# A change to a kernel

A Trainium2 kernel in raw Bass. Each change is traced through the code before it is run; then its result is given, and at the end why.

## The inputs

From the reference program:

~~~python
kernel_name = 'mk_metaformer_d1_conv_nhwc768_r2_e43b19'
~~~

The reference program's inputs, by name, type and shape:

~~~text
x: float32 [4, 32, 32, 384]
L0_conv_in_proj_w: float32 [384, 384]
L0_conv_conv_w: float32 [192, 1, 3, 3]
L0_conv_conv_b: float32 [192]
L0_conv_x_proj_w: float32 [4, 56, 192]
L0_conv_dt_projs_w: float32 [4, 192, 24]
L0_conv_dt_projs_b: float32 [4, 192]
L0_conv_A_logs: float32 [768, 16]
L0_conv_Ds: float32 [768]
L0_conv_out_norm_g: float32 [192]
L0_conv_out_norm_b: float32 [192]
L0_conv_out_proj_w: float32 [384, 192]
L0_ffn_Wg: float32 [8, 384]
L0_ffn_bg: float32 [8]
L0_ffn_W1: float32 [8, 469, 384]
L0_ffn_W2: float32 [8, 469, 384]
L0_ffn_W3: float32 [8, 384, 469]
~~~

## The kernel

This version passes the check below. Parts that the changes do not touch are left out, as marked.

~~~python
from contextlib import ExitStack
import concourse.bass as bass
from concourse import mybir
F32 = mybir.dt.float32
BF16 = mybir.dt.bfloat16
I32 = mybir.dt.int32
U32 = mybir.dt.uint32
ALU = mybir.AluOpType
ACT = mybir.ActivationFunctionType
AX_X = mybir.AxisListType.X
P = 128
NB, HH, WW, DM = 4, 32, 32, 384
L = HH * WW
DI, NS, R, ND = 192, 16, 24, 4
PAIRS = NB // 2
CG = 3
KC = DM // P
TT = L // P
HALF = 512
NE, F = 8, 469
# ... lines 21 to 26 left out
KORDER = (0, 2, 1, 3)
PREP = (2, 3, 0, 1)
ROW = DM + 3
MEAN, RSTD, NUM = DM, DM + 1, DM + 2
MAX_LOG = 80.5
F_LAST = F - (FC - 1) * P
def build(nc, x, w_in, conv_w, conv_b, w_xd, w_dt, bias_row, a_log, d_skip, ln_g, ln_b, w_out,
          w_gate, b_gate, w1, w2, w3, sel, ident_d, half_ones, tri_d, out):
    ctx = ExitStack()
    with ctx:
# ... lines 37 to 40 left out
        def sems(*ns):
            return [sem(n) for n in ns]
# ... lines 43 to 46 left out
        ident = sb("ident", [P, P])
# ... lines 48 to 51 left out
        one = sb("one", [P, 1])
        small = sb("small", [P, 16, 6])
        mv = sb("mv", [P, 16, 2])
        rstd = sb("rstd", [P, 16])
        gate = sb("gate", [P, TILES, NE])
        wg = sb("wg", [P, KC, NE])
# ... lines 58 to 60 left out
        ARENA = 51700
        arena = sb("arena", [P, ARENA])
# ... lines 63 to 68 left out
        GL = CG * L
        g3 = lambda ap: ap.rearrange("p (j l) -> p j l", j=CG)
        X = [carve(GL) for _ in range(U)]
        dA = [carve(GL) for _ in range(2)]
        delta, du = [None] * 2, [None] * 2
# ... lines 74 to 76 left out
        post_at = top[0]
# ... lines 78 to 86 left out
        wout = carve(CG * DM).rearrange("p (j m) -> p j m", j=CG)
# ... lines 88 to 90 left out
        dsk = carve(ND * CG).rearrange("p (k j) -> p k j", k=ND)
# ... lines 92 to 94 left out
        X3, dA3, delta3, du3 = ([g3(t) for t in ts_] for ts_ in (X, dA, delta, du))
        xc3, y3 = g3(xc), g3(y)
        xin = [X[b].rearrange("p (t c) -> p t c", t=TT) for b in range(2)]
        xnT = [dA[b].rearrange("p (k l) -> p k l", k=KC) for b in range(2)]
        padf = arena[:, 2 * GL:2 * GL + CG * PW * PW]
        pad = padf.rearrange("p (j h w) -> p j h w", j=CG, h=PW)
        acc3 = delta3[0]
        win = du[0][:, 0:KC * DM].rearrange("p (k m) -> p k m", k=KC)
        zs = arena[:, 10 * GL:11 * GL]
        zs3 = g3(zs)
# ... lines 105 to 110 stand in the diff
                 for i in range(2)]
        wxd = y[:, 0:CG * ND * P].rearrange("p (k j m) -> p k j m", k=ND, j=CG)
# ... lines 113 to 119 stand in the diff
        z2 = xc
        tn = [arena[:, xc_at + i * DM:xc_at + (i + 1) * DM] for i in range(4)]
        tnT = [arena[:, xc_at + (4 + i) * DM:xc_at + (5 + i) * DM].rearrange("p (k m) -> p k m", k=KC)
               for i in range(2)]
        top[0] = 0
        W1 = carve(KC * NE * F).rearrange("p (k n) -> p k n", k=KC)
        W2 = carve(KC * NE * F).rearrange("p (k n) -> p k n", k=KC)
        W3 = carve(FC * NE * DM).rearrange("p (k n) -> p k n", k=FC)
        assert top[0] <= post_at
        top[0] = trow0_at
        trow0f = carve(2 * TT * ROW)
        trow0 = trow0f.rearrange("p (t c) -> p t c", t=2 * TT)
# ... lines 132 to 140 left out
        base = carve(NE)
# ... lines 142 to 147 left out
        xsT = [carve(KC * P).rearrange("p (k m) -> p k m", k=KC) for _ in range(2)]
        act1 = [carve(F) for _ in range(2)]
        hid = [carve(F) for _ in range(2)]
        hidT = [carve(FC * P).rearrange("p (k m) -> p k m", k=FC) for _ in range(2)]
        yo = [carve(DM) for _ in range(2)]
        pad_row = sb("pad_row", [P, ROW])
        gap = sb("gap", [P, 4])
        psum = ctx.enter_context(nc.psum_tensor("psum", [P, 8, HALF], F32))
        bank = [psum[:, i, :] for i in range(8)]
        Y3 = psum[:, 0:6, :].rearrange("p (j h) n -> p j (h n)", j=CG)
        V3 = [psum[:, 2 + 2 * j:4 + 2 * j, :].rearrange("p h n -> p (h n)") for j in range(CG)]
        s_const, s_consts2, s_padrow, s_setup, s_vset, s_alog = sems(
            "const_loaded", "late_const_loaded", "pad_row_ready", "setup_done", "dve_setup", "a_log_clamped")
        s_x = sems("x_loaded_0", "x_loaded_1")
# ... lines 162 to 170 stand in the diff
        s_bcps, s_bc, s_dA, s_dbu, s_scan, s_hc, s_xfree = sems(
            "bc_in_psum", "bc_ready", "dA_ready", "dbu_ready", "scan_done", "hc_ready", "x_slot_free")
        s_yrow, s_skip, s_ysum, s_mean, s_yc, s_sq, s_var2, s_std2, s_yn, s_yg, s_zld, s_yz = sems(
            "y_row_taken", "skip_added", "y_summed", "mean_in_psum", "yc_ready", "sq_ready", "var_in_psum",
            "std2_ready", "yn_ready", "yg_ready", "z_loaded", "yz_ready")
        s_xr = sems("x_again_0", "x_again_1")
        s_ops, s_t, s_tv, s_ts, s_cols, s_num, s_tn, s_tTps, s_tT, s_gps, s_gate, s_tst = sems(
            "out_in_psum", "t_ready", "t_var_ready", "t_std_ready", "row_columns", "row_numbers", "tn_ready",
            "tnT_in_psum", "tnT_ready", "gate_in_psum", "gate_ready", "t_stored")
        s_vch, s_ach, s_gch = sems("dve_chain", "act_chain", "pool_chain")
        s_wl, s_t0, s_hot, s_cum, s_slot, s_scat, s_zf = sems(
# ... lines 182 to 184 left out
        s_yst = sems("y_tile_stored_0", "y_tile_stored_1")
        s_gap, s_xnn, s_eTps, s_eT, s_h, s_sil, s_hid, s_hTps, s_hT, s_yps, s_yo = sems(
            "gap_written", "tile_normed", "xsT_in_psum", "xsT_ready", "hidden_in_psum", "silu_ready", "hidden_ready",
# ... lines 188 to 193 stand in the diff
        @block.sync
        def _(sp):
            def load_x(p):
# ... lines 197 to 200 left out
            sp.dma_start(ident[:, :], ident_d).then_inc(s_const, 16)
            sp.dma_start(xin[1], x[1].rearrange("(t q) c -> q t c", q=P)).then_inc(s_x[1], 16)
            sp.dma_start(win, w_in).then_inc(s_win, 16)
            for dst, src in ((mean_w[:, :], half_ones), (tri[:, :], tri_d), (selw[0:96], sel), (A, a_log),
                             (cw, conv_w), (cb, conv_b), (brow, bias_row), (dsk, d_skip), (lng, ln_g),
                             (lnb, ln_b), (wout, w_out), (wg[:, :, :], w_gate),
                             (bg[:, :], b_gate.partition_broadcast(P))):
                sp.dma_start(dst, src).then_inc(s_const, 16)
            for p in range(PAIRS):
                if p:
                    sp.wait_ge(s_ops, 16 * p)
                sp.dma_start(wxd, w_xd).then_inc(s_wprep, 16)
                sp.dma_start(wdt[0:64], w_dt).then_inc(s_wprep, 16)
                sp.wait_ge(s_z, 6 * (p + 1))
                if p:
                    sp.wait_ge(s_zld, 16 * p)
                    sp.wait_ge(s_tst, 16)
                sp.dma_start(z_dram, zs).then_inc(s_zst, 16)
                def store_steps(i):
                    sp.wait_ge(s_du, ND * p + i + 1)
                    sp.dma_start(step_dram[i, 0], delta[i]).then_inc(s_stepst[i], 16)
                    sp.dma_start(step_dram[i, 1], du[i]).then_inc(s_stepst[i], 16)
                for i, kk in enumerate(PREP):
                    sp.wait_ge(s_split, ND * p + i + 1)
                    for r, part in enumerate(parts[i % 2]):
# ... lines 226 to 229 left out
                for i in range(2):
                    sp.wait_ge(s_scan, (ND * p + i + 1) * SN + C_SCAN)
                    sp.wait_ge(s_stepst[i], 32 * (p + 1))
                    sp.dma_start(delta[i], step_dram[i, 0]).then_inc(s_steps[i], 16)
# ... lines 234 to 253 stand in the diff
            sp.dma_start(trow0f, t_dram).then_inc(s_t0, 16)
            for k in range(KC):
                sp.dma_start(W2[:, k, :], w2[k]).then_inc(s_wl, 16)
# ... lines 257 to 259 left out
            def load_rows(n, slot_):
                sp.dma_start(xs[slot_], sorted_in[bass.ds(n * P, P), :]).then_inc(s_xs[slot_], 16)
# ... lines 262 to 268 left out
        def _(g):
            g.memset(pad_row[:, 0:NUM], 0.0).then_inc(s_gch, 1)
            g.iota(pad_row[:, NUM:NUM + 1].bitcast(I32), [[0, 1]], base=TOK, channel_multiplier=0).then_inc(s_gch, 1)
# ... lines 272 to 278 left out
                g.dma_start(sorted_in[n * P:(n + 1) * P, :], pad_row[:, :]).then_inc(s_zf, 16)
            for p in range(PAIRS):
                if p:
# ... lines 282 to 287 stand in the diff
                    c = ND * p + kk
                    with g.Fori(0, NS // U) as i:
                        for u in range(U):
                            n = i * U + u
                            g.wait_ge(s_bc, n * 4 + (c * 4 * NS + 4 + C_BC))
                            for j in range(CG):
# ... lines 294 to 302 stand in the diff
                    g.tensor_tensor(y3[:, j, :], y3[:, j, :], g3(z2)[:, j, :], ALU.mult).then_inc(s_yz, 1)
            g.iota(iota_n, [[1, NT]], base=0, channel_multiplier=0, allow_small_or_imprecise_dtypes=True)\
             .then_inc(s_gch, 1)
            g.iota(rev, [[-1, NE]], base=NE, channel_multiplier=0, allow_small_or_imprecise_dtypes=True)\
# ... lines 307 to 313 stand in the diff
            g.wait_ge(s_t0, 16)
            for t in range(2 * TT):
                g.indirect_dma_start(sorted_in, bass.IndirectOffsetOnAxis(slot_u[:, t:t + 1], 0),
                                     trow0[:, t, :], None).then_inc(s_scat, 16)
            def store_rows(n, slot_):
                g.wait_ge(s_gap, n + 1)
                g.wait_ge(s_yo, n + 1)
                g.tensor_tensor(gap[:, slot_:slot_ + 1], one[:, :], one[:, :], ALU.mult).then_inc(s_gap, 1)
                g.indirect_dma_start(out, bass.IndirectOffsetOnAxis(xs[slot_][:, NUM:NUM + 1].bitcast(U32), 0),
# ... lines 323 to 330 left out
        def _(a):
            count = [0]
            def own(ins):
                count[0] += 1
                ins.then_inc(s_ach, 1)
                a.wait_ge(s_ach, count[0])
            a.sem_inc(s_bc, C_BC)
            for p in range(PAIRS):
                a.wait_ge(s_var, p + 1)
                a.activation(rstd[:, :], rstd[:, :], ACT.Sqrt).then_inc(s_std, 1)
# ... lines 341 to 347 left out
                for q in range(6):
                    a.wait_ge(s_proj, p * 12 + 6 + q + 1)
                    j, h = q // 2, q % 2
                    a.activation(zs3[:, j, h * HALF:(h + 1) * HALF], bank[2 + q], ACT.Silu).then_inc(s_z, 1)
                if p:
                    a.wait_ge(s_gps, 16 * p)
                for j in range(CG):
                    a.wait_ge(s_conv, p * CG + j + 1)
                    a.activation(xcT3[:, j, :].rearrange("p (w h) -> p w h", w=WW),
                                 acc3[:, j, :].rearrange("p (h w) -> p w h", w=WW), ACT.Silu).then_inc(s_xc, 1)
                for j in range(CG):
                    a.activation(xc3[:, j, :], acc3[:, j, :], ACT.Silu).then_inc(s_xc, 1)
                a.preload_act_table_set("natural_log_exp_and_others")
                if p == 0:
                    a.wait_ge(s_alog, 1)
# ... lines 363 to 371 stand in the diff
                        a.wait_ge(s_stack[par], 96 * (2 * p + 1))
                    for h in range(2):
                        cs = slice(h * HALF, (h + 1) * HALF)
# ... lines 375 to 393 stand in the diff
                    a.wait_ge(s_hc, n * CG + (c * SN + CG - U * CG + C_HC))
                    for h in range(2):
                        for q, dst in enumerate((Bs[u], Cs[u])):
                            a.wait_ge(s_bcps, n * 4 + (c * 4 * NS + 2 * h + q + 1))
                            a.activation(dst[:, h * HALF:(h + 1) * HALF], bank[6 + q], ACT.Copy).then_inc(s_bc, 1)
                def exps(kk, n, u):
                    c = ND * p + kk
                    for j in range(CG):
                        a.wait_ge(s_scan, n * CG + (c * SN + j + 1 - 2 * CG + C_SCAN))
                        a.activation(dA3[u % 2][:, j, :], delta3[steps_of(kk)][:, j, :], ACT.Exp,
                                     scale=A[:, KORDER[kk], j, n:n + 1] if isinstance(n, int)
                                     else A[:, KORDER[kk], j, bass.ds(n, 1)]).then_inc(s_dA, 1)
                a.wait_ge(s_zst, 16 * (p + 1))
                a.wait_ge(s_du, ND * (p + 1))
                a.wait_ge(s_stack[0], 192 * (p + 1))
                a.wait_ge(s_stack[1], 192 * (p + 1))
                copies(0, 0, 0)
                for kk in range(ND):
                    if kk >= 2:
# ... lines 413 to 419 stand in the diff
                        copies(kk, u + 1, (u + 1) % U)
                    with a.Fori(1, NS // U - 1) as i:
                        for u in range(U):
                            exps(kk, i * U + u, u)
                            copies(kk, i * U + u + 1, (u + 1) % U)
                    for u in range(U):
                        n = NS - U + u
                        exps(kk, n, u)
                        if n + 1 < NS:
                            copies(kk, n + 1, (u + 1) % U)
                        elif kk + 1 < ND:
                            copies(kk + 1, 0, 0)
                for h in range(2):
                    cs = slice(h * HALF, (h + 1) * HALF)
                    a.wait_ge(s_yc, 2 * p + h + 1)
                    a.activation(sq3[:, :, cs], y3[:, :, cs], ACT.Square).then_inc(s_sq, 1)
                for h in range(2):
                    a.wait_ge(s_var2, 2 * p + h + 1)
                    a.activation(std[:, h * HALF:(h + 1) * HALF], bank[2 + h], ACT.Sqrt, bias=eps5[:, :])\
                     .then_inc(s_std2, 1)
                for j in range(CG):
# ... lines 441 to 462 stand in the diff
            a.preload_act_table(ACT.Silu)
            with a.Fori(0, NT // 2 - 1) as i:
                for u in range(2):
# ... lines 466 to 471 left out
        def _(v):
            count = [0]
            def own(ins):
                count[0] += 1
                ins.then_inc(s_vch, 1)
                v.wait_ge(s_vch, count[0])
            v.memset(eps5[:, :], 1e-5)
            v.memset(one[:, :], 1.0).then_inc(s_vset, 1)
            v.sem_inc(s_dbu, C_DBU)
            v.sem_inc(s_scan, C_SCAN)
            v.sem_inc(s_xfree, C_X)
            for p in range(PAIRS):
# ... lines 484 to 491 left out
                v.tensor_scalar(rstd[:, :], mv[:, :, 1], 1e-6, None, ALU.add).then_inc(s_var, 1)
                v.wait_ge(s_std, p + 1)
                own(v.reciprocal(rstd[:, :], rstd[:, :]))
                for b in range(2):
                    for t in range(TT):
                        q = b * TT + t
                        v.tensor_scalar(xin[b][:, t, :], xin[b][:, t, :], mv[:, q, 0:1], rstd[:, q:q + 1],
                                        ALU.subtract, ALU.mult).then_inc(s_xn, 1)
# ... lines 500 to 505 left out
                for q in range(6):
                    j, h = q // 2, q % 2
                    v.wait_ge(s_proj, p * 12 + q + 1)
                    v.tensor_copy(pad[:, j, 1 + 16 * h:17 + 16 * h, 1:1 + WW],
                                  bank[2 + q].rearrange("p (h w) -> p h w", w=WW)).then_inc(s_xh, 1)
                v.wait_ge(s_xh, p * 6 + 6)
                for t in range(9):
                    dy, dx = t // 3, t % 3
                    for j in range(CG):
                        src = pad[:, j, dy:dy + HH, dx:dx + WW]
                        dst = acc3[:, j, :].rearrange("p (h w) -> p h w", w=WW)
                        if t == 0:
                            ins = v.tensor_scalar(dst, src, cw[:, j, 0:1], cb[:, j:j + 1], ALU.mult, ALU.add)
                        else:
                            ins = v.scalar_tensor_tensor(dst, src, cw[:, j, t:t + 1], dst, ALU.mult, ALU.add)
                        if t == 8:
                            ins.then_inc(s_conv, 1)
# ... lines 523 to 531 stand in the diff
                    if i >= 2:
                        v.wait_ge(s_stack[par], 96 * (2 * p + 1))
                    own(v.tensor_tensor(res[lo], xd[par][lo], hi, ALU.subtract))
# ... lines 535 to 549 stand in the diff
                    c = ND * p + kk
                    if kk < 2:
                        v.wait_ge(s_du, ND * (p + 1))
                    else:
                        v.wait_ge(s_steps[kk - 2], 32 * (p + 1))
                    step = -1 if KORDER[kk] >= 2 else 1
                    with v.Fori(0, NS // U) as i:
                        for u in range(U):
                            n = i * U + u
                            v.wait_ge(s_bc, n * 4 + (c * 4 * NS + 3 + C_BC))
                            v.wait_ge(s_xfree, n + (c * NS + 1 - U + C_X))
                            v.tensor_tensor(X3[u], du3[steps_of(kk)], Bs[u][:, None, :].to_broadcast([P, CG, L]),
                                            ALU.mult).then_inc(s_dbu, 1)
                            v.wait_ge(s_dbu, n + (c * NS + 1 + C_DBU))
# ... lines 564 to 569 left out
                for j in range(CG):
                    ins = v.scalar_tensor_tensor(y3[:, j, :], xc3[:, j, :], dsk[:, 0, j:j + 1], y3[:, j, :],
# ... lines 572 to 574 left out
                v.wait_ge(s_xfree, ND * NS * (p + 1) + C_X)
                for j in range(CG):
                    v.tensor_tensor(y3[:, j, :].rearrange("p (h w) -> p h w", w=WW),
                                    Y3[:, j, :].rearrange("p (w h) -> p h w", w=WW),
                                    y3[:, j, :].rearrange("p (h w) -> p h w", w=WW), ALU.add).then_inc(s_ysum, 1)
                for h in range(2):
                    cs = slice(h * HALF, (h + 1) * HALF)
                    v.wait_ge(s_mean, 2 * p + 2)
                    v.tensor_tensor(y3[:, :, cs], y3[:, :, cs],
                                    bank[h][:, None, :].to_broadcast([P, CG, HALF]), ALU.subtract)\
                     .then_inc(s_yc, 1)
                v.wait_ge(s_std2, 2 * p + 2)
                own(v.reciprocal(std, std))
# ... lines 588 to 618 stand in the diff
                                bg[:, None, :].to_broadcast([P, 2 * TT, NE]), ALU.add).then_inc(s_gate, 1)
            v.wait_ge(s_gate, PAIRS)
            v.wait_ge(s_gch, 4)
            E3 = [P, TILES, NE]
            bc = lambda ap: ap[:, None, :].to_broadcast(E3)
            own(v.tensor_reduce(best, gate[:, :, :], AX_X, ALU.max))
            own(v.tensor_tensor(hot, gate[:, :, :], best[:, :, None].to_broadcast(E3), ALU.is_equal))
            own(v.tensor_tensor(hot, hot, bc(rev), ALU.mult))
            own(v.tensor_reduce(best, hot, AX_X, ALU.max))
            v.tensor_tensor(hot, bc(rev), best[:, :, None].to_broadcast(E3), ALU.is_equal).then_inc(s_hot, 1)
            v.wait_ge(s_cum, 2)
            inside = bank[3][:, 0:TILES * NE].rearrange("p (t e) -> p t e", e=NE)
            totals = bank[4][:, 0:TILES * NE].rearrange("p (t e) -> p t e", e=NE)
            for e in range(NE):
# ... lines 633 to 645 left out
            own(v.tensor_reduce(slot, pre, AX_X, ALU.add))
            v.tensor_copy(slot_u[:, :], slot).then_inc(s_slot, 1)
            own(v.tensor_tensor(cmp, iota_n[:, :, None].to_broadcast([P, NT, NE]),
                                ends[:, None, :].to_broadcast([P, NT, NE]), ALU.is_ge))
            own(v.tensor_reduce(ef, cmp, AX_X, ALU.add))
            own(v.tensor_scalar(ef, ef, float(NE - 1), None, ALU.min))
            v.tensor_copy(expert_i[:, :], ef).then_inc(s_slot, 1)
            v.wait_ge(s_scat, 16 * TILES)
            def norm(n, k, f):
                v.wait_ge(s_xs[k], f * 16 + 16)
                if not (isinstance(n, int) and n < 2):
                    v.wait_ge(s_eTps, n - 1)
                v.tensor_scalar(xn[k % 2], xs[k][:, 0:DM], xs[k][:, MEAN:MEAN + 1], xs[k][:, RSTD:RSTD + 1],
                                ALU.subtract, ALU.mult).then_inc(s_xnn, 1)
# ... lines 660 to 665 stand in the diff
                v.wait_ge(s_hTps, n + 1)
                v.tensor_copy(hidT[u][:, 0:FC - 1, :],
                              bank[5][:, 0:(FC - 1) * P].rearrange("p (k m) -> p k m", k=FC - 1)).then_inc(s_hT, 1)
                v.tensor_copy(hidT[u][0:F_LAST, FC - 1, :], bank[5][0:F_LAST, (FC - 1) * P:FC * P])\
                 .then_inc(s_hT, 1)
            def y_out(n, k, stored):
                u = k % 2
                v.wait_ge(s_yps, n + 1)
                if stored is not None:
                    v.wait_ge(s_yst[u], stored * 16)
                v.tensor_tensor(yo[u], bank[6 + u][:, 0:DM], xs[k][:, 0:DM], ALU.add).then_inc(s_yo, 1)
# ... lines 677 to 697 left out
        def _(pe):
# ... lines 699 to 701 left out
            for p in range(PAIRS):
                if p:
                    pe.wait_ge(s_tT, 16 * p)
                for b in range(2):
                    for k in range(KC):
                        for h in range(2):
                            q = (b * KC + k) * 2 + h
                            pe.wait_ge(s_xn, p * 16 + b * TT + 4 * h + 4)
# ... lines 710 to 719 left out
                for g in range(12):
# ... lines 721 to 723 left out
                    for b in range(2):
                        for k in range(KC):
                            ins = pe.matmul(bank[2 + g % 6][64 * b:64 * b + 64, :],
                                            win[:, k, j * 64:(j + 1) * 64],
# ... lines 728 to 753 stand in the diff
                    c = ND * p + kk
                    for h in range(2):
                        for q, st in enumerate((stackB[kk], stackC[kk])):
                            pe.wait_ge(s_bc, n * 4 + (c * 4 * NS + 2 * h + q - 1 + C_BC))
                            lhs = selw[0:96, n, :] if isinstance(n, int) else \
                                selw[0:96, bass.ds(n, 1), :].rearrange("k o m -> k (o m)")
                            pe.matmul(bank[6 + q], lhs, st[0:96, h * HALF:(h + 1) * HALF],
                                      start=True, stop=True).then_inc(s_bcps, 1)
                def sums(kk, n, u, last=False):
                    c = ND * p + kk
                    for j in range(CG):
                        pe.wait_ge(s_hc, n * CG + (c * SN + j + 1 + C_HC))
                        for h in range(2):
                            ins = pe.matmul(Y3[:, j, h * HALF:(h + 1) * HALF], ident[:, :],
                                            X3[u][:, j, h * HALF:(h + 1) * HALF], start=False, stop=last,
                                            skip_group_check=True)
                    ins.then_inc(s_xfree, 1)
                def open_sums():
                    for j in range(CG):
                        for h in range(2):
                            pe.matmul(Y3[:, j, h * HALF:(h + 1) * HALF], zero_mm[0:96, :],
# ... lines 775 to 780 stand in the diff
                open_sums()
                spread(0, 0)
                spread(0, 1)
                for kk in range(ND):
# ... lines 785 to 787 left out
                    with pe.Fori(0, NS // U - 1) as i:
                        for u in range(U):
                            spread(kk, i * U + u + 2)
                            sums(kk, i * U + u, u)
                    for u in range(U):
# ... lines 793 to 803 stand in the diff
                        ins = pe.matmul(bank[h], mean_w[:, :], y3[:, j, h * HALF:(h + 1) * HALF],
                                        start=(j == 0), stop=(j == CG - 1))
                    ins.then_inc(s_mean, 1)
                for h in range(2):
                    pe.wait_ge(s_sq, 2 * p + h + 1)
                    for j in range(CG):
# ... lines 810 to 840 stand in the diff
            pe.matmul(bank[4][:, 0:TILES * NE], ones[:, :], hotf, start=True, stop=True).then_inc(s_cum, 1)
            pe.wait_ge(s_slot, 2)
            pe.wait_ge(s_scat, 16 * TILES)
            pe.wait_ge(s_wl, 16 * (2 * KC + FC))
            expert_reg = [pe.alloc_register("expert_even"), pe.alloc_register("expert_odd")]
            def fetch_expert(n, u):
                at = expert_i[0:1, n:n + 1] if isinstance(n, int) else expert_i[0:1, bass.ds(n, 1)]
                pe.reg_load(expert_reg[u], at)
            def expert(u):
                return pe.snap(expert_reg[u], min_val=0, max_val=NE - 1)
            def rows_T(n, u):
                pe.wait_ge(s_xnn, n + 1)
                if not (isinstance(n, int) and n == 0):
                    pe.wait_ge(s_eT, n)
# ... lines 855 to 868 stand in the diff
                if not (isinstance(n, int) and n == 0):
                    pe.wait_ge(s_hT, n * 2)
                for k in range(FC):
                    m = P if k < FC - 1 else F_LAST
                    ins = pe.transpose(bank[5][0:m, k * P:(k + 1) * P], hid[u][:, k * P:k * P + m], ident[:, :])
                ins.then_inc(s_hTps, 1)
            def down(n, u, e):
                pe.wait_ge(s_hT, n * 2 + 2)
                if not (isinstance(n, int) and n < 2):
                    pe.wait_ge(s_yo, n - 1)
                for k in range(FC):
                    m = P if k < FC - 1 else F_LAST
                    ins = pe.matmul(bank[6 + u][:, 0:DM], hidT[u][0:m, k, :], W3[0:m, k, bass.ds(e * DM, DM)],
                                    start=(k == 0), stop=(k == FC - 1))
# ... lines 883 to 899 stand in the diff
            with pe.Fori(0, (NT - 4) // 2) as i:
                tile_step(i * 2 + 3, 1)
                tile_step(i * 2 + 4, 0)
            tile_step(NT - 1, 1, more=False)
            hidden_T(NT - 1, 1)
            down(NT - 1, 1, expert(1))
def kernel(**inputs):
# ... lines 907 to 920 left out
    for k in range(ND):
        for j in range(CG):
            for b in range(2):
                rows = slice(64 * b, 64 * b + 64)
# ... lines 925 to 969 left out
~~~

## The check

Each version is built for the chip and then run in the instruction-level simulator with its race detector on. The run must end, and the outputs must be finite and agree with the reference within bounds. A version can fail by a data race, a semaphore race, a deadlock, NaN or inf, wrong values, a read of memory that it has not written, or a refusal by the build. The simulator fills memory that was never written with NaN and refuses most reads of bytes that still belong to an earlier tile.

## Change 1, to the kernel above

~~~diff
--- before.py
+++ after.py
@@ -105,6 +105,7 @@
         xcT, xcT3 = X[0], X3[0]
         E = [X[1], X[2]]
         one_e = X[3]
+        ln_e = arena[:, post_at:post_at + GL]
         xd = [dA[0][:, 0:L], dA[0][:, L:2 * L]]
         res = dA[0][:, 2 * L:3 * L]
         parts = [[dA[1][:, (3 * i + r) * (L // 2):(3 * i + r + 1) * (L // 2)].bitcast(BF16) for r in range(3)]
@@ -113,7 +114,8 @@
         wdt = y[:, CG * ND * P:2 * CG * ND * P].rearrange("p (k j m) -> p k j m", k=ND, j=CG)
         top[0] = post_at
         trow = carve(2 * TT * ROW).rearrange("p (t c) -> p t c", t=2 * TT)
-        sq = trow.rearrange("p t c -> p (t c)")[:, TT * ROW:TT * ROW + GL]
+        row_of = trow.rearrange("p (t b) c -> p t b c", b=2)
+        sq = du[1]
         sq3 = g3(sq)
         std = carve(L)
         trow0_at = top[0]
@@ -162,9 +164,9 @@
         s_var, s_std, s_xn, s_xTps, s_xT, s_win, s_proj, s_xh, s_z, s_zst, s_pad, s_conv, s_xc = sems(
             "var_ready", "std_ready", "xn_ready", "xT_in_psum", "xT_ready", "win_loaded", "proj_in_psum",
             "xh_ready", "z_ready", "z_stored", "pad_cleared", "conv_done", "xc_ready")
-        s_wprep, s_xdps, s_xd, s_hi, s_split, s_vps, s_e, s_ln, s_u, s_vread, s_delta, s_du = sems(
-            "prep_weights", "xd_in_psum", "xd_ready", "hi_ready", "split_ready", "dt_in_psum", "exp_ready",
-            "ln_ready", "one_plus_e_ready", "dt_read", "delta_ready", "du_ready")
+        s_wprep, s_xdps, s_xd, s_hi, s_split, s_vps, s_abs, s_e, s_ln, s_u, s_vread, s_relu, s_delta, s_du = sems(
+            "prep_weights", "xd_in_psum", "xd_ready", "hi_ready", "split_ready", "dt_in_psum", "abs_ready",
+            "exp_ready", "ln_ready", "one_plus_e_ready", "dt_read", "relu_ready", "delta_ready", "du_ready")
         s_stack = sems("stack_loaded_0", "stack_loaded_1")
         s_stepst = sems("step_stored_0", "step_stored_1")
         s_steps = sems("step_loaded_0", "step_loaded_1")
@@ -188,6 +190,7 @@
             "hiddenT_in_psum", "hiddenT_ready", "y_tile_in_psum", "y_tile_ready")
         C_BC, C_DBU, C_SCAN, C_HC, C_X = 2, U, 2 * CG, U * CG, U
         N_CONST = 17
+        GROUPS = 2 * TT // 4
         SN = CG * NS
         steps_of = lambda kk: kk % 2
         block = ctx.enter_context(nc.Block())
@@ -234,20 +237,20 @@
                     sp.dma_start(du[i], step_dram[i, 1]).then_inc(s_steps[i], 16)
                 sp.wait_ge(s_xfree, ND * NS * (p + 1) + C_X)
                 def x_again(b):
-                    sp.dma_start(trow[:, b * TT:(b + 1) * TT, 0:DM],
+                    sp.dma_start(row_of[:, :, b, 0:DM],
                                  x[2 * p + b].rearrange("(t q) c -> q t c", q=P)).then_inc(s_xr[b], 16)
                 x_again(0)
+                x_again(1)
                 sp.wait_ge(s_skip, p + 1)
                 sp.wait_ge(s_zst, 16 * (p + 1))
                 sp.dma_start(z2, z_dram).then_inc(s_zld, 16)
                 if p + 1 < PAIRS:
                     load_x(p + 1)
-                sp.wait_ge(s_var2, 2 * (p + 1))
-                x_again(1)
                 if p + 1 < PAIRS:
-                    sp.wait_ge(s_cols, p + 1)
+                    sp.wait_ge(s_cols, GROUPS * (p + 1))
                     sp.wait_ge(s_num, p + 1)
                     sp.dma_start(t_dram, trow.rearrange("q t c -> q (t c)")).then_inc(s_tst, 16)
+            sp.wait_ge(s_var2, 2 * PAIRS)
             for k in range(KC):
                 sp.dma_start(W1[:, k, :], w1[k]).then_inc(s_wl, 16)
             sp.wait_ge(s_gps, 16 * PAIRS)
@@ -282,6 +285,9 @@
                     g.memset(padf, 0.0).then_inc(s_pad, 1)
                 for i, kk in enumerate(PREP):
                     c = ND * p + i
+                    g.wait_ge(s_relu, c + 1)
+                    g.wait_ge(s_ln, c + 1)
+                    g.tensor_tensor(delta[i % 2], delta[i % 2], ln_e, ALU.add).then_inc(s_delta, 1)
                     g.wait_ge(s_delta, c + 1)
                     g.tensor_tensor(du[i % 2], delta[i % 2], xc if kk < 2 else xcT, ALU.mult).then_inc(s_du, 1)
                 for kk in range(ND):
@@ -294,9 +300,9 @@
                                 g.wait_ge(s_scan, n * CG + (c * SN + j + 1 + C_SCAN))
                                 g.tensor_tensor(X3[u][:, j, :], X3[u][:, j, :], Cs[u], ALU.mult)\
                                  .then_inc(s_hc, 1)
-                g.wait_ge(s_var2, 2 * (p + 1))
-                g.iota(trow[:, :, NUM].bitcast(I32), [[P, 2 * TT]], base=p * 2 * L, channel_multiplier=1)\
-                 .then_inc(s_num, 1)
+                g.wait_ge(s_xfree, ND * NS * (p + 1) + C_X)
+                g.iota(row_of[:, :, :, NUM].bitcast(I32), [[P, TT], [L, 2]], base=p * 2 * L,
+                       channel_multiplier=1).then_inc(s_num, 1)
                 g.wait_ge(s_zld, 16 * (p + 1))
                 for j in range(CG):
                     g.wait_ge(s_yg, CG * p + j + 1)
@@ -307,7 +313,7 @@
              .then_inc(s_gch, 1)
             g.wait_ge(s_zf, 16 * NT)
             g.wait_ge(s_slot, 1)
-            g.wait_ge(s_cols, PAIRS)
+            g.wait_ge(s_cols, GROUPS * PAIRS)
             for t in range(2 * TT, TILES):
                 g.indirect_dma_start(sorted_in, bass.IndirectOffsetOnAxis(slot_u[:, t:t + 1], 0),
                                      trow[:, t - 2 * TT, :], None).then_inc(s_scat, 16)
@@ -363,9 +369,8 @@
                     own(a.activation(A, A, ACT.Exp))
                     own(a.mul(A, A, -1.0))
                 a.wait_ge(s_xc, 6 * (p + 1))
-                for i, kk in enumerate(PREP):
-                    c = ND * p + i
-                    par = i % 2
+                def xd_out(i):
+                    c, par = ND * p + i, i % 2
                     if i >= 2:
                         a.wait_ge(s_vps, 3 * (c - 1))
                         a.wait_ge(s_split, c - 1)
@@ -375,19 +380,26 @@
                         a.wait_ge(s_xdps, 2 * c + h + 1)
                         a.activation(xd[par][:, cs], bank[h], ACT.Identity, bias=brow).then_inc(s_xd, 1)
                         a.activation(parts[par][0][64:128, cs], bank[h][64:128, :], ACT.Copy).then_inc(s_hi, 1)
+                xd_out(0)
+                if p:
+                    a.wait_ge(s_tst, 16)
+                for i in range(ND):
+                    c, par = ND * p + i, i % 2
                     if i >= 2:
-                        a.wait_ge(s_delta, c - 1)
-                        a.wait_ge(s_stepst[par], 32 * (p + 1))
+                        a.wait_ge(s_relu, c - 1)
                     for j in range(CG):
                         a.wait_ge(s_vps, 3 * c + j + 1)
-                        ins = a.activation(g3(E[par])[:, j, :], V3[j], ACT.Abs)
-                    own(ins)
+                        a.activation(g3(E[par])[:, j, :], V3[j], ACT.Abs).then_inc(s_abs, 1)
+                    if i + 1 < ND:
+                        xd_out(i + 1)
+                    a.wait_ge(s_abs, CG * (c + 1))
                     a.activation(E[par], E[par], ACT.Exp, scale=-1.0).then_inc(s_e, 1)
                     a.wait_ge(s_e, c + 1)
                     if i:
+                        a.wait_ge(s_relu, c)
                         a.wait_ge(s_delta, c)
                     a.activation(one_e, E[par], ACT.Identity, bias=one[:, :]).then_inc(s_u, 1)
-                    a.activation(delta[par], E[par], ACT.Ln, bias=one[:, :]).then_inc(s_ln, 1)
+                    a.activation(ln_e, E[par], ACT.Ln, bias=one[:, :]).then_inc(s_ln, 1)
                 def copies(kk, n, u):
                     c = ND * p + kk
                     a.wait_ge(s_dbu, n + (c * NS + 1 - U + C_DBU))
@@ -413,7 +425,7 @@
                         a.wait_ge(s_steps[kk - 2], 32 * (p + 1))
                     for u in range(U):
                         exps(kk, u, u)
-                        if kk == 2 and u == 0:
+                        if kk == 2 and u == 1:
                             a.wait_ge(s_xfree, (ND * p + 2) * NS + C_X)
                             for j in range(CG):
                                 a.activation(y3[:, j, :], Y3[:, j, :], ACT.Copy).then_inc(s_yrow, 1)
@@ -441,22 +453,25 @@
                     a.wait_ge(s_yn, CG * p + j + 1)
                     a.activation(y3[:, j, :], y3[:, j, :], ACT.Identity, bias=lnb[:, j:j + 1],
                                  scale=lng[:, j:j + 1]).then_inc(s_yg, 1)
-                a.wait_ge(s_tv, p + 1)
-                a.activation(rstd[:, :], rstd[:, :], ACT.Sqrt).then_inc(s_ts, 1)
-                for q in range(2 * TT):
-                    n = 16 * p + q
-                    a.wait_ge(s_tTps, n + 1)
-                    if q >= 2:
-                        a.wait_ge(s_gps, n - 1)
-                    a.activation(tnT[q % 2], bank[q % 2][:, 0:KC * P].rearrange("p (k m) -> p k m", k=KC),
-                                 ACT.Copy).then_inc(s_tT, 1)
+                for g in range(GROUPS + 1):
+                    if g < GROUPS:
+                        a.wait_ge(s_tv, GROUPS * p + g + 1)
+                        a.activation(rstd[:, 4 * g:4 * g + 4], rstd[:, 4 * g:4 * g + 4], ACT.Sqrt).then_inc(s_ts, 1)
+                    if g:
+                        for q in range(4 * g - 4, 4 * g):
+                            n = 16 * p + q
+                            a.wait_ge(s_tTps, n + 1)
+                            if q >= 2:
+                                a.wait_ge(s_gps, n - 1)
+                            a.activation(tnT[q % 2], bank[q % 2][:, 0:KC * P].rearrange("p (k m) -> p k m", k=KC),
+                                         ACT.Copy).then_inc(s_tT, 1)
             a.wait_ge(s_scat, 16 * TILES)
             def xsT_out(n, u):
                 a.wait_ge(s_eTps, n + 1)
                 a.activation(xsT[u], bank[0][:, 0:KC * P].rearrange("p (k m) -> p k m", k=KC), ACT.Copy)\
                  .then_inc(s_eT, 1)
             def silu(n, u):
-                a.wait_ge(s_h, n + 1)
+                a.wait_ge(s_h, n * 2 + 1)
                 a.activation(act1[u], bank[1 + u][:, 0:F], ACT.Silu).then_inc(s_sil, 1)
             xsT_out(0, 0)
             xsT_out(1, 1)
@@ -523,9 +538,8 @@
                     if t < 8:
                         own(ins)
                 lo = slice(64, 128)
-                for i, kk in enumerate(PREP):
-                    c = ND * p + i
-                    par = i % 2
+                def split(i):
+                    c, par = ND * p + i, i % 2
                     hi, mid, low = (t[lo] for t in parts[par])
                     v.wait_ge(s_xd, 2 * c + 2)
                     v.wait_ge(s_hi, 2 * c + 2)
@@ -535,15 +549,21 @@
                     own(v.tensor_copy(mid, res[lo]))
                     own(v.tensor_tensor(res[lo], res[lo], mid, ALU.subtract))
                     v.tensor_copy(low, res[lo]).then_inc(s_split, 1)
+                split(0)
+                v.wait_ge(s_xc, 6 * (p + 1))
+                for i in range(ND):
+                    c, par = ND * p + i, i % 2
+                    if i >= 2:
+                        v.wait_ge(s_stepst[par], 32 * (p + 1))
+                    for j in range(CG):
+                        v.wait_ge(s_vps, 3 * c + j + 1)
+                        v.tensor_scalar(delta3[par][:, j, :], V3[j], 0.0, None, ALU.max).then_inc(s_vread, 1)
+                    if i + 1 < ND:
+                        split(i + 1)
                     v.wait_ge(s_u, c + 1)
                     own(v.scalar_tensor_tensor(one_e, one_e, -1.0, E[par], ALU.add, ALU.subtract))
-                    v.wait_ge(s_ln, c + 1)
-                    for j in range(CG):
-                        ins = v.scalar_tensor_tensor(delta3[par][:, j, :], V3[j], 0.0, delta3[par][:, j, :],
-                                                     ALU.max, ALU.add)
-                        ins.then_inc(s_vread, 1)
                     v.wait_ge(s_vread, CG * (c + 1))
-                    v.tensor_tensor(delta[par], delta[par], one_e, ALU.subtract).then_inc(s_delta, 1)
+                    v.tensor_tensor(delta[par], delta[par], one_e, ALU.subtract).then_inc(s_relu, 1)
                 v.wait_ge(s_stack[0], 192 * (p + 1))
                 v.wait_ge(s_stack[1], 192 * (p + 1))
                 for kk in range(ND):
@@ -588,31 +608,36 @@
                 v.wait_ge(s_sq, 2 * p + 2)
                 for j in range(CG):
                     v.tensor_tensor(y3[:, j, :], y3[:, j, :], std, ALU.mult).then_inc(s_yn, 1)
-                for q in range(2 * TT + 1):
-                    if q < 2 * TT:
-                        if q % TT == 0:
-                            v.wait_ge(s_xr[q // TT], 16 * (p + 1))
-                        v.wait_ge(s_ops, 16 * p + q + 1)
-                        v.tensor_tensor(trow[:, q, 0:DM], bank[4 + q % 4][:, 0:DM], trow[:, q, 0:DM], ALU.add)\
-                         .then_inc(s_t, 1)
-                    if q:
-                        v.wait_ge(s_t, 16 * p + q)
-                        ins = v.bn_stats(small[:, q - 1, :], trow[:, q - 1, 0:DM])
-                own(ins)
-                for t in range(2 * TT):
-                    ins = v.bn_aggr(mv[:, t, :], small[:, t, :])
-                own(ins)
-                v.tensor_scalar(rstd[:, :], mv[:, :, 1], 1e-5, None, ALU.add).then_inc(s_tv, 1)
-                v.wait_ge(s_ts, p + 1)
-                own(v.reciprocal(rstd[:, :], rstd[:, :]))
-                v.tensor_copy(trow[:, :, MEAN], mv[:, :, 0])
-                v.tensor_copy(trow[:, :, RSTD], rstd[:, :]).then_inc(s_cols, 1)
+                for b in range(2):
+                    v.wait_ge(s_xr[b], 16 * (p + 1))
                 v.wait_ge(s_yz, CG * (p + 1))
-                for q in range(2 * TT):
-                    if q >= 4:
-                        v.wait_ge(s_tTps, 16 * p + q - 3)
-                    v.tensor_scalar(tn[q % 4], trow[:, q, 0:DM], mv[:, q, 0:1], rstd[:, q:q + 1],
-                                    ALU.subtract, ALU.mult).then_inc(s_tn, 1)
+                for g in range(GROUPS + 1):
+                    rows = range(4 * g, 4 * g + 4)
+                    if g < GROUPS:
+                        for q in rows:
+                            v.wait_ge(s_ops, 16 * p + q + 1)
+                            v.tensor_tensor(trow[:, q, 0:DM], bank[4 + q % 4][:, 0:DM], trow[:, q, 0:DM], ALU.add)\
+                             .then_inc(s_t, 1)
+                        for q in rows:
+                            v.wait_ge(s_t, 16 * p + q + 1)
+                            ins = v.bn_stats(small[:, q, :], trow[:, q, 0:DM])
+                        own(ins)
+                        for q in rows:
+                            ins = v.bn_aggr(mv[:, q, :], small[:, q, :])
+                        own(ins)
+                        v.tensor_scalar(rstd[:, 4 * g:4 * g + 4], mv[:, 4 * g:4 * g + 4, 1], 1e-5, None, ALU.add)\
+                         .then_inc(s_tv, 1)
+                    if g:
+                        before = slice(4 * g - 4, 4 * g)
+                        v.wait_ge(s_ts, GROUPS * p + g)
+                        own(v.reciprocal(rstd[:, before], rstd[:, before]))
+                        v.tensor_copy(trow[:, before, MEAN], mv[:, before, 0])
+                        v.tensor_copy(trow[:, before, RSTD], rstd[:, before]).then_inc(s_cols, 1)
+                        for q in range(4 * g - 4, 4 * g):
+                            if q >= 4:
+                                v.wait_ge(s_tTps, 16 * p + q - 3)
+                            v.tensor_scalar(tn[q % 4], trow[:, q, 0:DM], mv[:, q, 0:1], rstd[:, q:q + 1],
+                                            ALU.subtract, ALU.mult).then_inc(s_tn, 1)
                 v.wait_ge(s_gps, 16 * (p + 1))
                 v.tensor_tensor(gate[:, p * 2 * TT:(p + 1) * 2 * TT, :],
                                 bank[2][:, 0:2 * TT * NE].rearrange("p (t e) -> p t e", e=NE),
@@ -660,6 +685,7 @@
             def gated(n, k):
                 u = k % 2
                 v.wait_ge(s_sil, n + 1)
+                v.wait_ge(s_h, n * 2 + 2)
                 v.tensor_tensor(hid[u], act1[u], bank[3 + u][:, 0:F], ALU.mult).then_inc(s_hid, 1)
             def hidT_out(n, k):
                 u = k % 2
@@ -728,26 +754,30 @@
                                             xnT[b][:, k, h * HALF:(h + 1) * HALF], start=(k == 0), stop=(k == KC - 1))
                     ins.then_inc(s_proj, 1)
                 pe.wait_ge(s_wprep, 32 * (p + 1))
-                for i, kk in enumerate(PREP):
-                    k = KORDER[kk]
-                    c = ND * p + i
+                def xd_rows(i):
+                    kk, c = PREP[i], ND * p + i
                     src = xc3 if kk < 2 else xcT3
                     pe.wait_ge(s_xc, 6 * p + (6 if kk < 2 else 3))
                     if i:
                         pe.wait_ge(s_hi, 2 * c)
                     for h in range(2):
                         for j in range(CG):
-                            ins = pe.matmul(bank[h], wxd[:, k, j, :], src[:, j, h * HALF:(h + 1) * HALF],
+                            ins = pe.matmul(bank[h], wxd[:, KORDER[kk], j, :], src[:, j, h * HALF:(h + 1) * HALF],
                                             start=(j == 0), stop=(j == CG - 1))
                         ins.then_inc(s_xdps, 1)
-                    if i == 0:
-                        pe.wait_ge(s_z, 6 * (p + 1))
+                xd_rows(0)
+                pe.wait_ge(s_z, 6 * (p + 1))
+                for i in range(ND):
+                    c = ND * p + i
+                    if i + 1 < ND:
+                        xd_rows(i + 1)
                     pe.wait_ge(s_xd, 2 * c + 2)
                     for j in range(CG):
                         if i:
                             pe.wait_ge(s_vread, CG * (c - 1) + j + 1)
+                            pe.wait_ge(s_abs, CG * (c - 1) + j + 1)
                         for h in range(2):
-                            ins = pe.matmul(bank[2 + 2 * j + h], wdt[0:64, k, j, :],
+                            ins = pe.matmul(bank[2 + 2 * j + h], wdt[0:64, KORDER[PREP[i]], j, :],
                                             xd[i % 2][0:64, h * HALF:(h + 1) * HALF], start=True, stop=True)
                         ins.then_inc(s_vps, 1)
                 def spread(kk, n):
@@ -775,6 +805,7 @@
                                       selw[0:96, 0:HALF // P, :].rearrange("k n m -> k (n m)"),
                                       start=True, stop=False, skip_group_check=True)
                 pe.wait_ge(s_vread, CG * ND * (p + 1))
+                pe.wait_ge(s_abs, CG * ND * (p + 1))
                 pe.wait_ge(s_hi, 2 * ND * (p + 1))
                 pe.wait_ge(s_stack[0], 192 * (p + 1))
                 pe.wait_ge(s_stack[1], 192 * (p + 1))
@@ -793,11 +824,9 @@
                         n = NS - U + u
                         if n + 2 < NS:
                             spread(kk, n + 2)
-                        elif n + 2 == NS and kk + 1 < ND:
-                            spread(kk + 1, 0)
+                        elif kk + 1 < ND:
+                            spread(kk + 1, n + 2 - NS)
                         sums(kk, n, u, last=(kk % 2 == 1 and u == U - 1))
-                    if kk + 1 < ND:
-                        spread(kk + 1, 1)
                 pe.wait_ge(s_ysum, CG * (p + 1))
                 for h in range(2):
                     for j in range(CG):
@@ -810,31 +839,42 @@
                         ins = pe.matmul(bank[2 + h], mean_w[:, :], sq3[:, j, h * HALF:(h + 1) * HALF],
                                         start=(j == 0), stop=(j == CG - 1))
                     ins.then_inc(s_var2, 1)
+                def project(q):
+                    for w in range(2):
+                        if q >= 4:
+                            pe.wait_ge(s_t, p * 16 + q + w - 3)
+                    for j in range(CG):
+                        for b in range(2):
+                            ins = pe.matmul(bank[4 + (q + b) % 4][:, 0:DM],
+                                            y3[64 * b:64 * b + 64, j, q // 2 * P:(q // 2 + 1) * P],
+                                            wout[64 * b:64 * b + 64, j, :], start=(j == 0), stop=(j == CG - 1))
+                            if j == CG - 1:
+                                ins.then_inc(s_ops, 1)
+                def rows_to_channels(q):
+                    pe.wait_ge(s_tn, 16 * p + q + 1)
+                    if q >= 2:
+                        pe.wait_ge(s_tT, 16 * p + q - 1)
+                    for k in range(KC):
+                        ins = pe.transpose(bank[q % 2][:, k * P:(k + 1) * P], tn[q % 4][:, k * P:(k + 1) * P],
+                                           ident[:, :])
+                    ins.then_inc(s_tTps, 1)
+                def gates(q):
+                    pe.wait_ge(s_tT, 16 * p + q + 1)
+                    for k in range(KC):
+                        ins = pe.matmul(bank[2][:, q * NE:(q + 1) * NE], tnT[q % 2][:, k, :], wg[:, k, :],
+                                        start=(k == 0), stop=(k == KC - 1))
+                    ins.then_inc(s_gps, 1)
                 pe.wait_ge(s_yz, CG * (p + 1))
-                for q in range(2 * TT):
-                    b, t = q // TT, q % TT
-                    if q >= 4:
-                        pe.wait_ge(s_t, p * 16 + q - 3)
-                    for j in range(CG):
-                        ins = pe.matmul(bank[4 + q % 4][:, 0:DM], y3[64 * b:64 * b + 64, j, t * P:(t + 1) * P],
-                                        wout[64 * b:64 * b + 64, j, :], start=(j == 0), stop=(j == CG - 1))
-                    ins.then_inc(s_ops, 1)
-                for q in range(2 * TT + 1):
-                    if q < 2 * TT:
-                        pe.wait_ge(s_tn, 16 * p + q + 1)
-                        if q >= 2:
-                            pe.wait_ge(s_tT, 16 * p + q - 1)
-                        for k in range(KC):
-                            ins = pe.transpose(bank[q % 2][:, k * P:(k + 1) * P], tn[q % 4][:, k * P:(k + 1) * P],
-                                               ident[:, :])
-                        ins.then_inc(s_tTps, 1)
-                    if q >= 1:
-                        n = q - 1
-                        pe.wait_ge(s_tT, 16 * p + n + 1)
-                        for k in range(KC):
-                            ins = pe.matmul(bank[2][:, n * NE:(n + 1) * NE], tnT[n % 2][:, k, :], wg[:, k, :],
-                                            start=(k == 0), stop=(k == KC - 1))
-                        ins.then_inc(s_gps, 1)
+                for g in range(GROUPS + 1):
+                    if g < GROUPS:
+                        project(4 * g)
+                        project(4 * g + 2)
+                    if g:
+                        for q in range(4 * g - 4, 4 * g):
+                            rows_to_channels(q)
+                            if q:
+                                gates(q - 1)
+                gates(2 * TT - 1)
             pe.wait_ge(s_hot, 1)
             hotf = hot.rearrange("p t e -> p (t e)")
             pe.matmul(bank[3][:, 0:TILES * NE], tri[:, :], hotf, start=True, stop=True).then_inc(s_cum, 1)
@@ -855,14 +895,14 @@
                 for k in range(KC):
                     ins = pe.transpose(bank[0][:, k * P:(k + 1) * P], xn[u][:, k * P:(k + 1) * P], ident[:, :])
                 ins.then_inc(s_eTps, 1)
-            def hidden(n, u, e):
-                pe.wait_ge(s_eT, n + 1)
-                if not (isinstance(n, int) and n < 2):
-                    pe.wait_ge(s_hid, n - 1)
-                for w, bk in ((W1, bank[1 + u]), (W2, bank[3 + u])):
-                    for k in range(KC):
-                        ins = pe.matmul(bk[:, 0:F], xsT[u][:, k, :], w[:, k, bass.ds(e * F, F)],
-                                        start=(k == 0), stop=(k == KC - 1))
+            def hidden(w, bk, n, u, e):
+                if w is W1:
+                    pe.wait_ge(s_eT, n + 1)
+                    if not (isinstance(n, int) and n < 2):
+                        pe.wait_ge(s_hid, n - 1)
+                for k in range(KC):
+                    ins = pe.matmul(bk[:, 0:F], xsT[u][:, k, :], w[:, k, bass.ds(e * F, F)],
+                                    start=(k == 0), stop=(k == KC - 1))
                 ins.then_inc(s_h, 1)
             def hidden_T(n, u):
                 pe.wait_ge(s_hid, n + 1)
@@ -883,17 +923,18 @@
                 ins.then_inc(s_yps, 1)
             def tile_step(n, u, more=True):
                 e, e_before = expert(u), expert(1 - u)
-                hidden(n, u, e)
+                hidden(W1, bank[1 + u], n, u, e)
+                hidden_T(n - 1, 1 - u)
+                hidden(W2, bank[3 + u], n, u, e)
                 if more:
                     fetch_expert(n + 1, 1 - u)
-                hidden_T(n - 1, 1 - u)
-                if more:
                     rows_T(n + 1, 1 - u)
                 down(n - 1, 1 - u, e_before)
             fetch_expert(0, 0)
             rows_T(0, 0)
             rows_T(1, 1)
-            hidden(0, 0, expert(0))
+            hidden(W1, bank[1], 0, 0, expert(0))
+            hidden(W2, bank[3], 0, 0, expert(0))
             fetch_expert(1, 1)
             tile_step(1, 1)
             tile_step(2, 0)
~~~

### Trace

1. Hunks in order.
- Views: `ln_e = arena[:, post_at:post_at + GL]`, `row_of` (row q = 2t+b), and `sq` moved to `du[1]`.
- Semaphores: `s_abs`, `s_relu`, and `GROUPS = 4`.
- sync: both `x_again` loads early through `row_of`; `s_cols` counted by group; the `s_var2` wait moved before W1.
- Pool: adds `ln_e` into delta and increments `s_delta`; iota is reshaped and waits `s_xfree`; `s_cols` wait is 16.
- ACT: `xd_out` runs one ahead, Abs has its own counts, Ln goes to `ln_e`, the Y3 copy moves to u==1, Sqrt and tnT run in groups, and silu waits 2n+1.
- DVE: `split` runs one ahead, relu reads V3 early, the row stage is grouped, and `gated` waits `s_h` 2n+2.
- PE: `xd_rows` one ahead, `s_abs` waits, spread(kk+1,1) before the last sums, `project`/`rows_to_channels`/`gates`, and `hidden` split in two.

2. Where does `ln_e` lie? GL = 3072. W1+W2+W3 take 11256+11256+12288 = 34800 columns, asserted at or below `post_at`. `zs` ends at 11·GL = 33792, so `ln_e` misses it. `ln_e` is the first 3072 of trow's 6192 columns. trow is overwritten in pair 0, so no constant needed by pair 1 lies there. The carves after `post_at` are left out; whether a stack begins there cannot be read.

3. Does `ln_e` in pair 1 overwrite trow before its store has read it? ACT has `if p: a.wait_ge(s_tst, 16)` before the first Ln. DVE's last trow reads (tn rows 12 to 15) precede `s_tn` 16, then `s_tTps` 16, which ACT waited on in pair 0. Closed. `x_again` writes trow after `s_xfree`, long after Pool's last add, since ACT waits `s_du` before the copies.

4. `sq = du[1]`. Its last DVE read is in kk=3; Square waits `s_yc`, a later DVE result. PE reads it before `s_var2`. Pair 1 writes `du[1]` at item 1, after PE's projections. `load_x` is partly left out; `xin` is X[0] and X[1], and `win` is `du[0]`. W1 covers columns 0 to 11256, below 6·GL, so it cannot meet `du[1]`.

5. Delta stage, items 0 to 3, pair 0.
- PE: xd_rows(0), xd_rows(1) (`s_hi` 2), V(0) (`s_xd` 2), xd_rows(2) (`s_hi` 4), V(1) (`s_xd` 4, vread and abs 1..3).
- ACT: xd_out(0), Abs(0), xd_out(1), Exp, u, Ln; Abs(1), xd_out(2) (`s_vps` 3, `s_split` 1, `s_stack[0]` 96).
- DVE: split(0), relu(0), split(1), correction(0), relu(1), split(2).
Every wait has an earlier supplier. Item 2 on DVE waits `s_stepst[0]` 32. Could the left-out placement of `store_steps(0)` sit behind split(3)? Before the change ACT held item 2 on that same store and DVE's split(3) followed it, so a placement behind split(3) would already have hung. No cycle.

6. Overwrites in this stage. `E[par]` at item 2: ACT waits `s_relu` c-1 = 1, after DVE's item-0 read; its own Ln(0) finished before `s_delta` 1. `one_e`: ACT waits `s_relu` c, raised by the reader. `ln_e`: ACT waits `s_delta` c, raised by Pool's add. `delta[0]` at item 0 aliases `acc3`, read by ACT Silu; DVE waits `s_xc` 6. At item 2 `s_stepst[0]` covers Pool's read and the store. Pool's du write at item 2 waits `s_relu` 3, which follows DVE's store wait. PE overwrites V3[j] only after both `s_vread` and `s_abs`. All closed.

7. Arithmetic: max(x,0) − ((1+e)−1−e) + ln(1+e) is the former sum in another order. The correction is tiny, so only rounding changes.

8. Can ACT Abs and DVE max read one bank together? Both wait only `s_vps` 3c+j+1, and V3[j] is banks 2+2j and 3+2j. Nothing orders these reads, whereas formerly DVE waited `s_ln`. The Trainium skill, in PSUM — Partial Sum Buffer, says ACT and DVE reads of one bank and quadrant at the same time raise `PSUM_COLLISION` on silicon. This is a real chip hazard. The check is the simulator with a race detector; two reads leave no byte conflict, and no printed line shows that it counts read against read. This stays open as the main risk.

9. Scan boundary. At kk=1, n=15, PE runs spread(2,1) before sums(15). Its waits need three ACT copies of (2,0), which need Pool's hc of item 12, not sums(15). ACT at kk=2 does exps(2,0), copies(2,1), exps(2,1), then waits for all sums of kk=1. copies(2,1) draws on spread(2,1), already issued; exps(2,1) needs scan item 15, whose slot was freed by sums(11). PE's start of kk=2 is partly left out, but both spreads precede it. No cycle.

10. `row_of`: loads write rows 2t+b, shape [P,8,384]. Iota gives p·2048 + 128t + 1024b + partition, the right token. Gate columns and slots use the same q, and scatter follows NUM, so row order does not change the output.

11. Row stage. project(0) writes banks 4 and 5 from partition halves 0 and 64; project(2) writes 6 and 7. Parity fixes each bank to one half, so the two row tiles never share a bank. project(4) waits `s_t` 1 and 2; project(14) waits 11 and 12. `s_ops` rises 1, 2 in PE completion order.
Group trips: DVE g=0 raises tv 1. PE g=1 does rows 4..7, then transposes 0..3. DVE g=1 raises tv 2, waits ts 1, makes tn 0..3. ACT g=1 does Sqrt(1), then q 0..3; q=3 waits gps 2, supplied by gates(1). PE reaches project(8) after gates(2), needing tT 3. DVE g=4 waits tTps 9..12, given in PE g=3. PE g=4 finishes 12..15, and the trailing `gates(15)` makes gps 16. tn aliases z2, and DVE waits `s_yz` first. Closed.

12. Stores and totals: `s_cols` rises four times per pair, matching 4 and 8 (`GROUPS * PAIRS` = 8, correcting the 16 in step 1). Pool's iota in pair 1 waits `s_xfree`, which follows ACT's `s_tst` wait, so it cannot overtake the store.

13. Experts. W1(n) raises `s_h` to 2n+1 and W2(n) to 2n+2; silu and `gated` match. W1's wait `s_hid` n-1 frees banks 1+u, 3+u and act1[u]. W2(n) now follows hidden_T(n-1), needing gated(n-1) and hidT_out(n-2). down(n-2) precedes W1(n) and already waits for hidT_out(n-2), so DVE cannot have it behind gated(n). xsT[1-u] is overwritten after rows_T(n+1), which follows W2(n-1). Closed.

14. Weighing. No unordered write, count error or cycle was found. The riskiest new write is Ln into `ln_e`, closed by `a.wait_ge(s_tst, 16)` and `a.wait_ge(s_delta, c)`. What remains is the simultaneous ACT and DVE read of V3, a possible bank conflict if the detector counts reads against reads, and the unseen carve at `post_at`. The forecast is a pass with that reservation.

Verdict before the run: it passes the check (chance of passing: 68 in 100).

### Result

The version failed with a data race.

~~~text
PsumBankConflict: PSUM bank conflict (core 0): Activation READ(psum) and the earlier DVE READ(psum) both use PSUM bank 2, partitions 0-31, and nothing orders them: the earlier instruction is DVE instruction #94 and engine Activation is only synchronized with DVE instructions through #89.
Prior Instruction I-4751 : DVE TensorScalarPtr wait:S[dt_in_psum]>=1 out=[dt.float32@arena_set+18432:[[51700, 128], [1, 1024]]] in=[dt.float32@psum_set+1024:[[4096, 128], [1, 1024]], 0] op0=AluOpType.max reverse0=False op1=AluOpType.bypass reverse1=False apply_transpose=False is_tensor_scalar_addr=False is_scalar_tensor_tensor=False is_tensor_tensor_scan=False negate_second_output=False  update:S[dt_read]++1
Current Instruction I-1301 : ACT Activation wait:S[dt_in_psum]>=1 out=[dt.float32@arena_set+3072:[[51700, 128], [1, 1024]]] in=[dt.float32@psum_set+1024:[[4096, 128], [1, 1024]], 0, 1, 0] func=ActivationFunctionType.Abs  update:S[abs_ready]++1
~~~

## Trying a fix

Step 8 found this fault and left it open: DVE's `ALU.max` and ACT's `Abs` both wait only `dt_in_psum` 1 before reading bank 2, the first bank of `V3[0]`. DVE instruction #94 lies beyond #89, the last that ACT had seen. A repair must order each pair of reads; `s_abs` already counts every `Abs`.

~~~diff
--- before.py
+++ after.py
@@ -558,4 +558,5 @@
                     for j in range(CG):
                         v.wait_ge(s_vps, 3 * c + j + 1)
+                        v.wait_ge(s_abs, CG * c + j + 1)
                         v.tensor_scalar(delta3[par][:, j, :], V3[j], 0.0, None, ALU.max).then_inc(s_vread, 1)
                     if i + 1 < ND:
~~~

`s_abs` reaches `CG * c + j + 1` only when `Abs` of item c, part j has completed, so the two reads of `V3[j]` cannot meet. `Abs` of item i waits at most for `s_relu` of item i-2, which DVE raises earlier, so no cycle arises. PE still waits for both readers. The remaining risk is a hidden second fault, chiefly whatever the left-out carves place under `ln_e`. Chance of passing: 82 in 100.

The patched version failed with a data race.

~~~text
RaceCondition: Single-core race (core 0)
WRITE(arena) without proper synchronization with prior op READ(arena) which is DVE instruction #93, but this WRITE is only synchronized with DVE instructions through #92.
Prior Instruction I-4748 : DVE TensorCopy wait:S[dve_chain]>=17 out=[dt.bfloat16@arena_set+6650368:[[103400, 64], [1, 1024]]] in=[dt.float32@arena_set+3323136:[[51700, 64], [1, 1024]]]  update:S[split_ready]++1
Current Instruction I-4761 : DVE TensorTensor wait:S[hi_ready]>=4 out=[dt.float32@arena_set+3323136:[[51700, 64], [1, 1024]]] in=[dt.float32@arena_set+3322112:[[51700, 64], [1, 1024]], dt.bfloat16@arena_set+6651392:[[103400, 64], [1, 1024]]] op=AluOpType.subtract  update:S[dve_chain]++1
~~~

### A second try, on top of the first

The bank conflict is gone, and another fault that it hid now shows. DVE instruction #93 is the last copy of `split(0)`: it reads `res[lo]` and raises `split_ready`. The writer is the first subtract of `split(1)`, into the same `res[lo]`, ordered only behind #92. Formerly the correction stood between two splits, and its `v.wait_ge(s_vread, CG * (c + 1))` covered the copy, because that count came from later DVE instructions. The change moved `split(i + 1)` ahead of it, and step 6 never examined `res`. The repair has to wait for the preceding copy's completion. `s_split` counts those copies one per item, so item c needs count c. A wait inside `split` covers all items of both pairs; the other shared scratch, `one_e`, already follows `s_u`.

~~~diff
--- before.py
+++ after.py
@@ -546,4 +546,5 @@
                     if i >= 2:
                         v.wait_ge(s_stack[par], 96 * (2 * p + 1))
+                    v.wait_ge(s_split, c)
                     own(v.tensor_tensor(res[lo], xd[par][lo], hi, ALU.subtract))
                     own(v.tensor_copy(mid, res[lo]))
~~~

Before the subtract of item c exactly c copies have been issued, all by DVE itself, so `v.wait_ge(s_split, c)` is always met and orders the overwrite of `res` behind the last read. At c = 0 it is void. No count changes and no cycle can form. A third fault may still be hidden: the run stopped early in the delta stage, and the regrouped row stage and the place of `ln_e` remain unproved. Chance of passing: 77 in 100.

The patched version passed the check.

The pass confirms both waits: `s_abs` orders the two readers of `V3[j]`, and `s_split` protects `res`. The patched version was not run on a chip. The first wait gives up the overlap of max and Abs on one j and makes PE's `s_abs` waits redundant. The second bites only between `split(0)` and `split(1)` of a pair, since `own` on the correction already covers the copy before each later split. The first try's "at most" is too narrow: `Abs` also waits `s_vps`, hence `s_vread` of the previous item, which DVE raises earlier too.

## Why change 1 failed

Two engines in one PSUM bank and quadrant at the same time conflict, reads against reads included; the rule is in PSUM — Partial Sum Buffer. Before the change `v.wait_ge(s_ln, c + 1)` kept DVE's reads of `V3` behind ACT's. That page reports the error for ScalarE read with VectorE read on 20 of 20 executes, colliding readers mostly getting wrong data.

For `res`, queue order on one engine is not completion: the race detector asks for a wait that covers the last read before the overwrite.

The trace in hindsight. Step 8 found the pair and cited the page, then argued "two reads leave no byte conflict" and left it as a risk. The check's list does not name a bank conflict, but the run reported one under data race. Step 14 kept it as a reservation and still forecast a pass.

Step 6's "All closed" skipped `res`. Between the copy in `split(0)` and the first subtract of `split(1)` stand three max instructions, and no DVE wait there covers that copy. The second run reported exactly this, so step 14's "No unordered write" was false too.

Step 9 undercounts the waits of `spread(2, 1)`. Its last matmul also needs the first two copies of (2,1), and these stand behind `exps(2, 0)` and need Pool's hc of item 13. None of that needs sums(15), so the step's "No cycle" holds.

To carry over. When a read of a PSUM bank is moved ahead of the wait that kept it behind another engine's read of the same bank and quadrant, check that some wait still orders the two, whichever comes first. A shared wait on the producing matmul does not order them, and two reads collide too. When a stage is moved ahead on one engine, check whether a wait that it now overtakes had covered its scratch.
